# A change to a kernel

A Trainium2 kernel in raw Bass. Each change is traced through the code before it is run; then its result is given, and at the end why.

## The inputs

From the reference program:

~~~python
kernel_name = 'mk_conv_preact_d2_conv_nchw512_r4_bf2af3'
~~~

The reference program's inputs, by name, type and shape:

~~~text
x: float32 [8, 128, 16, 16]
L0_conv_sin: float32 [256, 16]
L0_conv_cos: float32 [256, 16]
L0_conv_w_qkvo: float32 [512, 128]
L0_conv_b_qkvo: float32 [512]
L0_conv_w_lepe: float32 [128, 1, 5, 5]
L0_conv_b_lepe: float32 [128]
L0_conv_w_proj: float32 [128, 128]
L0_conv_b_proj: float32 [128]
L1_conv_norm_w: float32 [128]
L1_conv_norm_b: float32 [128]
L1_conv_W_in: float32 [128, 32]
L1_conv_conv_w: float32 [64, 1, 4]
L1_conv_conv_b: float32 [64]
L1_conv_W_x: float32 [34, 64]
L1_conv_W_dt: float32 [64, 2]
L1_conv_b_dt: float32 [64]
L1_conv_A_log: float32 [64, 16]
L1_conv_D: float32 [64]
L1_conv_W_out: float32 [32, 64]
L1_conv_proj_w: float32 [128, 128]
L1_conv_proj_b: float32 [128]
L1_conv_skip_scale: float32 [1]
~~~

## The kernel

This version passes the check below. Parts that the changes do not touch are left out, as marked.

~~~python
from contextlib import ExitStack
import concourse.bass as bass
from concourse import mybir
F32 = mybir.dt.float32
BF16 = mybir.dt.bfloat16
ALU = mybir.AluOpType
ACT = mybir.ActivationFunctionType
AX_X = mybir.AxisListType.X
P = 128
B, C, H, W = 8, 128, 16, 16
T = H * W
HEADS, HD = 8, 16
Q, CM = 4, 32
DI, DS, DCONV, DTR = 64, 16, 4, 2
GROUPS, DD = 8, 8
KS, PAD = 5, 2
WP = W + 2 * PAD
ROUNDS = 9
SHIFTS = (0, 1, WP, WP + 1)
GN_EPS = LN_EPS = 1e-5
NPARTS = 3
def columns(widths):
    at, out = 0, {}
    for name, width in widths:
        out[name] = (at, width)
        at += width
    return out, at
W0, W0_COLS = columns([("wqkvo", 4 * C), ("bqkvo", 4), ("wlepe", Q * ROUNDS), ("blepe", 1), ("wproj", C),
                       ("bproj", 1), ("cos", T), ("sin", T)])
# ... lines 30 to 38 stand in the diff
            return ctx.enter_context(nc.sbuf_tensor(name, shape, dt))
        sems = {}
        def S(name):
            if name not in sems:
                sems[name] = ctx.enter_context(nc.semaphore(name))
            return sems[name]
# ... lines 45 to 52 stand in the diff
        negA0, negA = sb("negA0", [P, GROUPS]), sb("negA", [P, GROUPS])
        bout = sb("bout", [P, 1])
        pick = sb("pick", [P, 4, P], BF16)
        xg0, e_qk, r_qk = sb("xg0", [P, T]), sb("e_qk", [P, 2, T]), sb("r_qk", [P, 2, T])
        QK, kraw = sb("QK", [P, 2, T]), sb("kraw", [P, T])
        qsum, Mq, nmx, Ex, sumE, rE, ksum, Mk = (sb(n, [P, w]) for n, w in (
            ("qsum", 1), ("Mq", P), ("nmx", 1), ("Ex", T), ("sumE", 1), ("rE", 1), ("ksum", 1), ("Mk", P)))
        vS, oS = sb("vS", [P, T]), [sb(f"oS_{j}", [P, T]) for j in range(2)]
        vpad = sb("vpad", [P, WP * WP + SHIFTS[-1]])
        V4 = sb("V4", [P, Q, WP * WP])
        t1, t2 = sb("t1", [P, 2, T]), sb("t2", [P, 2, T])
        QKR = [sb(f"QKR_{j}", [P, 2, T]) for j in range(2)]
# ... lines 65 to 72 stand in the diff
        xk = [sb(f"xk_{j}", [P, T]) for j in range(2)]
        xs = [sb(f"xs_{j}", [P, 2, T]) for j in range(2)]
        zs = [sb(f"zs_{j}", [P, 2, T]) for j in range(2)]
        ab, rl, em, lnu, um1, cor, dl1 = (sb(n, [P, 2 * T]) for n in ("ab", "rl", "em", "lnu", "um1", "cor", "dl1"))
        Z = sb("Z", [P, 2, 2 * T])
        parts = [sb(f"part{i}", [P, 2, 2 * T], BF16) for i in range(NPARTS)]
# ... lines 79 to 87 left out
        F0, F1, F2, F3, Y, D = (ctx.enter_context(nc.psum_tensor(n, [P, 512], F32))
                                for n in ("F0", "F1", "F2", "F3", "Y", "D"))
# ... lines 90 to 92 left out
        def wt(name, i=0, n=None, rows=P):
            for tile, table in ((W0s, W0), (W1s, W1), (CCs, CC)):
                if name in table:
                    a, w = table[name]
                    n = w if n is None else n
                    return tile[0:rows, a + i:a + i + n]
        def wait(eng, name, count):
            if not isinstance(count, int) or count > 0:
                eng.wait_ge(S(name), count)
# ... lines 102 to 108 left out
        def periods(eng, chains, start, unit, finish):
            weights, front, mid, tail, back = chains
# ... lines 111 to 113 left out
            def period(b, j, ahead=3, behind=True):
# ... lines 115 to 123 left out
                for g in range(GROUPS):
                    seg = iter(range(SIDES * g, SIDES * (g + 1)))
                    unit(b, j, g, lambda: segment(works, next(seg)), ahead > 0)
            f, m, t, w = PROLOGUE
            run([begin(tail, 0, 0, t[0]), begin(mid, 0, 0, m[0]), begin(mid, 1, 1, m[1]), begin(front, 0, 0, f[0]),
                 begin(front, 1, 1, f[1]), begin(front, 2, 0, f[2]), begin(weights, 0, 0, w[0])], 5 * SEGMENTS)
            start()
            period(0, 0, behind=False)
            with eng.Fori(0, (B - 4) // 2) as pair:
                period(2 * pair + 1, 1)
                period(2 * pair + 2, 0)
            for left in (2, 1, 0):
                period(B - 1 - left, (B - 1 - left) % 2, ahead=left)
            finish()
            run([begin(back, B - 1, 1)], SEGMENTS)
# ... lines 139 to 145 stand in the diff
        xn_dram = nc.dram_tensor("xn_scratch", [P, DCONV - 1 + T], F32).ap()
        bc_dram = nc.dram_tensor("bc_scratch", [2, DS, 2 * 2 * T], F32).ap()
        x_dram = x.rearrange("b c h w -> c b (h w)")
        out_dram = out.rearrange("b c h w -> c b (h w)")
# ... lines 150 to 189 stand in the diff
                            p0 = 64 * half + 32 * kg
# ... lines 191 to 197 stand in the diff
                for _ in range(SIDES):
                    side()
            def weights(b, j):
                yield from ()
            periods(sp, (weights, front, mid, tail, back), lambda: None, unit, lambda: None)
            sp.wait_ge(S("stored"), 16 * B)
        @block.tensor
        def _(pe):
# ... lines 206 to 246 stand in the diff
                    nc.tensor.transpose(F0[:, P * blk:P * blk + P], QKR[j][:, 1, P * blk:P * blk + P], wt("ident"))
# ... lines 248 to 262 stand in the diff
                        wait(pe, "xl_ready", b)
                    at = 2 * (n // 3) * WP + 2 * (n % 3)
                    for q in range(Q):
                        img = V4[:, q, :].rearrange("p (h w) -> p h w", h=WP)
                        last = mm(F1[CM * q:CM * q + CM, 0:T], wpatch[:, ROUNDS * q + n, :],
# ... lines 268 to 293 stand in the diff
                    last = mm(F2[DI * half:DI * half + DI, :], wtap[:], quarters(half), start=True, stop=True)
                last.then_inc(S("xp_done"), 1)
                yield 6
                pe.wait_ge(S("xs_ready"), b + 1)
# ... lines 298 to 324 stand in the diff
                wait(pe, "decay_ready", 2 * u + half)
                mm(D[:], pick[0:NPARTS * 32, g % 4, :], R[j][:, g // 4, 0, half, :],
                   start=True, stop=True).then_inc(S("delta_bc"), 1)
            def broadcast_du(u, j, g):
                wait(pe, "b_ready", u)
                for half in range(2):
                    last = mm(DU[:, half, :], pick[0:NPARTS * 32, g % 4, :], R[j][:, g // 4, 1, half, :],
                              start=True, stop=True)
                last.then_inc(S("du_bc"), 1)
            def collect(b, g):
                pe.wait_ge(S("hc_ready"), GROUPS * b + g + 1)
                if g == 0:
                    wait(pe, "y1_ready", b)
                for half in range(2):
                    last = mm(Y[64 * half:64 * half + 64, :], wt("place", DI * g, DI),
                              hst[g % 4][:, 512 * half:512 * half + 512], start=(g == 0), stop=(g == GROUPS - 1))
                last.then_inc(S("y_summed"), 1)
# ... lines 342 to 350 stand in the diff
                ahead = g + LEAD < GROUPS or more
                side()
                if ahead:
                    if g + LEAD == GROUPS:
                        pe.wait_ge(S("regrouped"), 16 * 4 * NPARTS * (b + 2))
                    broadcast_delta(u, j2, g2, 0)
# ... lines 357 to 362 left out
                elif not isinstance(b, int) or b > 0:
                    collect(b - 1, GROUPS + g - LAG)
                side()
                if ahead:
                    broadcast_delta(u, j2, g2, 1)
            def finish():
                for g in range(GROUPS - LAG, GROUPS):
                    collect(B - 1, g)
            setup()
            periods(pe, (weights, front, mid, tail, back), start, unit, finish)
# ... lines 373 to 436 stand in the diff
                wait(act, "y1_ready", b - 1)
                af(flat(xs[j][:]), F2[:], ACT.Silu, bias=wt("convb")).then_inc(S("xs_ready"), 1)
                act.wait_ge(S("z_done"), b + 1)
# ... lines 440 to 455 stand in the diff
                nc.scalar.copy(bc[:], F2[0:2 * 2 * DS, :]).then_inc(S("bc_ready"), 1)
                yield 12
# ... lines 458 to 476 stand in the diff
                if half == 0:
                    wait(act, "h_ready", u - 3)
                act.wait_ge(S("delta_bc"), 2 * u + half + 1)
                af(dec[g % 4][:, 2 * half:2 * half + 2, 1:T], D[:].rearrange("p (q t) -> p q t", q=2)[:, :, 1:T],
                   ACT.Exp, scale=negA[:, g:g + 1]).then_inc(S("decay_ready"), 1)
            def start():
                act.wait_ge(S("negA_ready"), 1)
                for g in range(LEAD):
                    for half in range(2):
                        decay(g, g, half)
            def unit(b, j, g, side, more):
                u, g2 = GROUPS * b + g + LEAD, (g + LEAD) % GROUPS
                for half in range(2):
                    side()
                    side()
                    if g + LEAD < GROUPS or more:
# ... lines 493 to 499 stand in the diff
        @block.gpsimd
        def _(pool):
            tt = nc.gpsimd.tensor_tensor
            nc.gpsimd.memset(vpad[:], 0.0).then_inc(S("vpad_zero"), 1)
            for j in range(2):
                nc.gpsimd.memset(XN[j][:, 0:DCONV - 1], 0.0).then_inc(S("borders_zero"), 1)
            for tile in dec:
# ... lines 507 to 532 stand in the diff
                side()
                side()
                u = GROUPS * b + g
                pool.wait_ge(S("h_ready"), u + 1)
                if g == 0:
                    pool.wait_ge(S("bc_copied"), 16 * 2 * (b + 1))
                tt(hst[g % 4][:], hst[g % 4][:], flat(Cs[j][:]), ALU.mult).then_inc(S("hc_ready"), 1)
                side()
                side()
            def weights(b, j):
                yield from ()
            periods(pool, (weights, front, mid, tail, back), lambda: None, unit, lambda: None)
        @block.vector
# ... lines 546 to 691 stand in the diff
                                       op0=ALU.add, op1=ALU.add).then_inc(S("f3_read"), 1)
            def times_b(b, u, j, g):
                dve.wait_ge(S("du_bc"), u + 1)
                if g == 0:
                    dve.wait_ge(S("bc_copied"), 16 * 2 * (b + 1))
                wait(dve, "h_ready", u - 1)
                v.tensor_tensor(bin_[g % 2][:], flat(DU[:]), flat(Bs[j][:]), ALU.mult).then_inc(S("b_ready"), 1)
            def unit(b, j, g, side, more):
                u = GROUPS * b + g
                if g + 1 < GROUPS:
# ... lines 702 to 708 left out
                wait(dve, "y_summed", u - 3)
                v.tensor_tensor_scan(hst[g % 4][:], flat(dec[g % 4][:]), bin_[g % 2][:], 0.0,
                                     ALU.mult, ALU.add).then_inc(S("h_ready"), 1)
# ... lines 712 to 714 left out
            periods(dve, (weights, front, mid, tail, back), lambda: times_b(0, 0, 0, 0), unit, lambda: None)
def kernel(**inputs):
# ... lines 717 to 729 left out
    wlepe = np.zeros((2, 2, CM, Q, 3, 3), f)
    w5 = np.zeros((C, 6, 6), f)
    w5[:, :KS, :KS] = a["L0_conv_w_lepe"][:, 0]
    wlepe[:] = w5.reshape(Q, CM, 3, 2, 3, 2).transpose(3, 5, 1, 0, 2, 4)
    wlepe = wlepe.reshape(P, Q * ROUNDS)
    w0 = pack(W0, W0_COLS, {
        "wqkvo": a["L0_conv_w_qkvo"].T, "bqkvo": a["L0_conv_b_qkvo"].reshape(4, C).T,
        "wlepe": wlepe, "blepe": col(a["L0_conv_b_lepe"]),
# ... lines 738 to 741 left out
    wz = np.zeros((DCONV, CM, DI), f)
    wz[DCONV - 1] = W_in[DI:].T
    for qq in range(2):
        for half in range(2):
            c, m = slice(CM * (2 * qq + half), CM * (2 * qq + half) + CM), slice(DI * half, DI * half + DI)
            wout[m, qq, c] = W_out.T
    wbc = np.zeros((2, DI, 2, 2 * DS), f)
    for half in range(2):
        wbc[half, :, half] = W_x[DTR:].T
    wbc = wbc.reshape(P, 2 * 2 * DS)
    both = lambda v: np.concatenate([v, v], 0)
    w1 = pack(W1, W1_COLS, {
        "lnw": col(a["L1_conv_norm_w"]), "lnb": col(a["L1_conv_norm_b"]), "wxp": np.tile(W_in[:DI].T, (DCONV, 1)), "wz": wz.reshape(P, DI),
        "convw": np.repeat(a["L1_conv_conv_w"][:, 0, :].T, CM, 0),
# ... lines 756 to 758 left out
        "alog": a["L1_conv_A_log"].reshape(GROUPS, DD * DS).T, "D": col(both(a["L1_conv_D"])), "wout": wout,
# ... lines 760 to 762 left out
    ident = np.eye(P, dtype=f)
    head = (c[:, None] // HD == c[None] // HD).astype(f)
    rot = np.zeros((P, P), f)
    rot[c[1::2], c[0::2]] = -1
    rot[c[0::2], c[1::2]] = 1
    pick = np.zeros((NPARTS, 32, 4, P), f)
    place = np.zeros((P, GROUPS, DI), f)
    for g in range(GROUPS):
        place[c, g, DD * g + c // DS] = 1
    for s in range(4):
        pick[:, DD * s + c // DS, s, c] = 1
    cc = pack(CC, CC_COLS, {
        "ident": ident, "head": head, "headq": head * f(HD ** -0.5 / T), "rot": rot,
        "group": (c[:, None] // 4 == c[None] // 4).astype(f) / 4,
        "groupsum": (c[:, None] // 4 == c[None] // 4).astype(f) / (4 * T), "center": ident - f(1 / C),
        "mean": np.full((P, P), 1 / C, f), "zeps": np.full((P, 1), 1e-6, f),
        "half": (c[:, None] // DI == c[None] // DI).astype(f), "eps": np.full((P, 1), LN_EPS, f),
        "ident32": ident[:, :CM] + ident[:, CM:2 * CM] + ident[:, 2 * CM:3 * CM] + ident[:, 3 * CM:],
        "pick": pick.reshape(NPARTS * 32, 4 * P), "place": place})
    nc = bacc.Bacc("TRN2", target_bir_lowering=False, num_devices=1)
    arrays, args = {}, []
    for name, v in (("x", a["x"]), ("w0", w0), ("w1", w1), ("cc", cc)):
        arrays[name] = np.ascontiguousarray(v)
        args.append(nc.dram_tensor(name, v.shape, mybir.dt.from_np(v.dtype), kind="ExternalInput").ap())
    out = nc.dram_tensor("out", (B, C, H, W), F32, kind="ExternalOutput").ap()
# ... lines 788 to 790 left out
~~~

## The check

Each version is built for the chip and then run in the instruction-level simulator with its race detector on. The run must end, and the outputs must be finite and agree with the reference within bounds. A version can fail by a data race, a semaphore race, a deadlock, NaN or inf, wrong values, a read of memory that it has not written, or a refusal by the build. The simulator fills memory that was never written with NaN and refuses most reads of bytes that still belong to an earlier tile. The race detector takes semaphore waits and drains, with what follows from them, as order. Queue order serves between TensorE's matmuls and transposes, except in the row-tile case below; on another engine it does not order a compute instruction's write after an earlier compute instruction's read, whatever the distance. It also counts as data races, when nothing orders them, two engines on one PSUM bank and 32-partition quadrant, reads included; two matmuls from different row tiles of one tiling mode into one bank and quadrant; and two Pool instructions in which different Q7 cores both read or both write the same 16 partitions, the cores being counted from each operand's start partition. A wait on an engine's compute instruction covers its earlier compute instructions. Most reads of SBUF or PSUM bytes last written under another tensor's name are refused, padding included.

## Change 1, to the kernel above

~~~diff
--- before.py
+++ after.py
@@ -30,9 +30,9 @@
 W1, W1_COLS = columns([("lnw", 1), ("lnb", 1), ("wxp", DI), ("wz", DI), ("convw", DI), ("convb", 1),
                        ("wBC", 2 * 2 * DS), ("wdt_in", P), ("wdt_out", P), ("bdt", 1), ("alog", GROUPS), ("D", 1),
                        ("wout", 2 * P), ("pw", C), ("pb", 1), ("skip", 1)])
-CC, CC_COLS = columns([("group", P), ("ident", P), ("head", P), ("headq", P), ("rot", P), ("groupsum", P),
-                       ("center", P), ("mean", P), ("half", P), ("eps", 1), ("zeps", 1),
-                       ("pick", 4 * P), ("place", GROUPS * DI), ("ident32", CM)])
+CC, CC_COLS = columns([("group", P), ("ident", P), ("head", P), ("headq", P), ("rot", P), ("groupsum", P), ("center", P),
+                       ("mean", P), ("half", P), ("eps", 1), ("zeps", 1), ("pick", 4 * P), ("place", GROUPS * DI),
+                       ("ident32", CM)])
 def block_kernel(nc, x, w0, w1, cc, out):
     with ExitStack() as ctx:
         def sb(name, shape, dt=F32):
@@ -45,8 +45,8 @@
         X = sb("X", [P, B, T])
         W0s, W1s, CCs = sb("W0s", [P, W0_COLS]), sb("W1s", [P, W1_COLS]), sb("CCs", [P, CC_COLS])
         gst, gmv, gin = sb("gst", [P, B, 6]), sb("gmv", [P, B, 2]), sb("gin", [P, B, 2])
-        gavg, gnv, gln, grs, gnm = (sb(n, [P, B, w]) for n, w in
-                                    (("gavg", 2), ("gnv", 1), ("gln", 1), ("grs", 1), ("gnm", 1)))
+        gavg, gnv, gln, grs, gsq = (sb(n, [P, B, w]) for n, w in
+                                    (("gavg", 2), ("gnv", 1), ("gln", 1), ("grs", 1), ("gsq", 1)))
         wpatch = sb("wpatch", [P, Q * ROUNDS, CM])
         wtap = sb("wtap", [P, DI])
         wdt = sb("wdt", [P, P])
@@ -65,8 +65,8 @@
         lz, zS = sb("lz", [P, T]), [sb(f"zS_{j}", [P, T]) for j in range(2)]
         KVT, KVM = sb("KVT", [P, 4, P]), [sb(f"KVM_{j}", [P, P]) for j in range(2)]
         u1, u2, u3 = sb("u1", [P, T]), sb("u2", [P, T]), sb("u3", [P, T])
-        x1sq, gi, ga, nv, lnv, rs, nm = (sb(n, [P, w]) for n, w in (
-            ("x1sq", T), ("gi", 2), ("ga", 2), ("nv", 1), ("lnv", 1), ("rs", 1), ("nm", 1)))
+        x1sq, gi, ga, nv, lnv, rs = (sb(n, [P, w]) for n, w in (
+            ("x1sq", T), ("gi", 2), ("ga", 2), ("nv", 1), ("lnv", 1), ("rs", 1)))
         xg, sq, lr, rr, xl = (sb(n, [P, T]) for n in ("xg", "sq", "lr", "rr", "xl"))
         XN = [sb(f"XN_{j}", [P, DCONV - 1 + T]) for j in range(2)]
         XN4 = sb("XN4", [P, Q, T])
@@ -139,7 +139,7 @@
         SIDES = 4
         SEGMENTS = SIDES * GROUPS
         IDLE = 100 * SEGMENTS
-        PROLOGUE = ((0, 32, 64), (32, 64), (64,), (32,))
+        PROLOGUE = ((0, 36, 67), (37, 66), (66,), (2,))
         LAG = 1
         LEAD = 2
         v_dram = nc.dram_tensor("v_scratch", [P, WP * WP + SHIFTS[-1]], F32).ap()
@@ -150,40 +150,43 @@
         block = ctx.enter_context(nc.Block())
         @block.sync
         def _(sp):
-            sp.dma_start(X[:, 0:B // 2, :], x_dram[:, 0:B // 2, :]).then_inc(S("x_loaded"), 16)
+            sp.dma_start(X[:, 0:1, :], x_dram[:, 0:1, :]).then_inc(S("x_loaded"), 16)
             sp.dma_start(CCs[:, 0:P], cc[:, 0:P]).then_inc(S("group_loaded"), 16)
-            sp.dma_start(CCs[:, P:], cc[:, P:]).then_inc(S("cc_loaded"), 16)
+            cc_split = CC["pick"][0]
+            sp.dma_start(CCs[:, P:cc_split], cc[:, P:cc_split]).then_inc(S("cc_loaded"), 16)
+            sp.dma_start(X[:, 1:, :], x_dram[:, 1:, :]).then_inc(S("x_loaded"), 16)
+            sp.dma_start(CCs[:, cc_split:], cc[:, cc_split:]).then_inc(S("w1_loaded"), 16)
             sp.dma_start(W1s[:], w1).then_inc(S("w1_loaded"), 16)
             def front(b, j):
-                yield 14
+                yield 5
                 sp.wait_ge(S("vpad_ready"), b + 1)
                 sp.dma_start(v_dram, vpad[:]).then_inc(S("v_out"), 16)
-                yield 16
+                yield 22
                 sp.wait_ge(S("v_out"), 16 * (b + 1))
                 for n, off in enumerate(SHIFTS):
                     sp.dma_start(V4[CM * n:CM * n + CM, :, :],
                                  v_dram[:, off:off + WP * WP].rearrange("(q c) n -> c q n", q=Q)).then_inc(
                                      S("v_shifted"), 16)
             def mid(b, j):
-                yield 30
+                yield 23
                 sp.wait_ge(S("xn_ready"), b + 1)
                 sp.dma_start(xn_dram, XN[j][:]).then_inc(S("xn_out"), 16)
-                yield 30
+                yield 31
                 sp.wait_ge(S("xn_out"), 16 * (b + 1))
                 for k in range(DCONV):
                     sp.dma_start(XN4[CM * k:CM * k + CM, :, :],
                                  xn_dram[:, k:k + T].rearrange("(q c) t -> c q t", q=Q)).then_inc(S("xn_shifted"), 16)
             def tail(b, j):
-                yield 10
+                yield 5
                 sp.wait_ge(S("bc_ready"), b + 1)
                 sp.dma_start(bc_dram.rearrange("w s (h n) -> h (w s) n", h=2), bc[:]).then_inc(S("bc_out"), 16)
-                yield 12
+                yield 11
                 sp.wait_ge(S("bc_out"), 16 * (b + 1))
                 for which, copies in enumerate((Bs[j], Cs[j])):
                     sp.dma_start(flat(copies[:]), bc_dram[which].unsqueeze(0).broadcast_to(
                         [DD, DS, 2 * 2 * T])).then_inc(S("bc_copied"), 16)
                 for i in range(NPARTS):
-                    yield (12, 14, 16)[i]
+                    yield (14, 20, 21)[i]
                     sp.wait_ge(S(f"part{i}_ready"), b + 1)
                     for half in range(2):
                         for kg in range(2):
@@ -191,7 +194,7 @@
                             sp.dma_start(R[j][32 * i:32 * i + 32, kg, :, half, :],
                                          parts[i][p0:p0 + 32, :, :]).then_inc(S("regrouped"), 16)
             def back(b, j):
-                yield 28
+                yield 29
                 sp.wait_ge(S("f3_read"), b + 2)
                 sp.dma_start(out_dram[:, bass.ds(b, 1), :], X[:, bass.ds(b, 1), :]).then_inc(S("stored"), 16)
             def unit(b, j, g, side, more):
@@ -206,41 +209,47 @@
             mm = nc.tensor.matmul
             def setup():
                 pe.wait_ge(S("group_loaded"), 16)
-                pe.wait_ge(S("gin_ready"), 1)
-                mm(F0[:, 0:2 * B], wt("group"), gin[:].rearrange("p b s -> p (b s)"),
+                averages(0, 0, 1, F0)
+                pe.wait_ge(S("cc_loaded"), 16)
+                pe.wait_ge(S("wqkvo_loaded"), 16)
+            def averages(k, lo, hi, bank):
+                pe.wait_ge(S("gin_ready"), k + 1)
+                mm(bank[:, 0:2 * (hi - lo)], wt("group"), gin[:, lo:hi, :].rearrange("p b s -> p (b s)"),
                    start=True, stop=True).then_inc(S("gavg_done"), 1)
-                pe.wait_ge(S("cc_loaded"), 16)
+            def weights(b, j):
+                yield 0
+                averages(1, 1, B, F3)
+                yield 0
+                pe.wait_ge(S("gavg_ready"), 2)
                 pe.wait_ge(S("w0_loaded"), 16)
-            def weights(b, j):
-                yield 0
-                pe.wait_ge(S("w1_loaded"), 16)
+                pe.wait_ge(S("w1_loaded"), 32)
                 mm(F3[:, 0:P], wt("wdt_in", rows=DTR), wt("wdt_out", rows=DTR), start=True, stop=True)
                 mm(F3[:, P:P + 1], wt("pw"), wt("lnb"), start=True, stop=True).then_inc(S("wprod_done"), 1)
             def front(b, j):
-                yield 0
+                yield 3
                 pe.wait_ge(S("xg0_ready"), b + 1)
                 wait(pe, "kvm_ready", b)
                 for i in range(2):
                     last = mm(F0[:, T * i:T * i + T], wt("wqkvo", C * i, C), xg0[:], start=True, stop=True)
                 last.then_inc(S("qk_done"), 1)
-                yield 4
+                yield 7
                 pe.wait_ge(S("qk_act"), 2 * b + 2)
                 for i in range(2):
                     last = mm(F0[:, T * i:T * i + T], wt("wqkvo", C * (2 + i), C), xg0[:], start=True, stop=True)
                 last.then_inc(S("vo_done"), 1)
-                yield 8
+                yield 12
                 pe.wait_ge(S("k_ready"), b + 1)
                 pe.wait_ge(S("mq_ready"), b + 1)
                 pe.wait_ge(S("o_ready"), b + 1)
                 mm(F0[:, 0:T], Mq[:], kraw[:], start=True, stop=True).then_inc(S("eff_done"), 1)
-                yield 16
+                yield 20
                 pe.wait_ge(S("kk_ready"), b + 1)
                 mm(F0[:], wt("rot"), flat(QK[:]), start=True, stop=True).then_inc(S("rot_done"), 1)
-                yield 20
+                yield 24
                 pe.wait_ge(S("mk_ready"), b + 1)
                 pe.wait_ge(S("t2_ready"), b + 1)
                 mm(F0[:, 0:T], Mk[:], QK[:, 0, :], start=True, stop=True).then_inc(S("den_done"), 1)
-                yield 22
+                yield 28
                 pe.wait_ge(S("rope_ready"), b + 1)
                 pe.wait_ge(S("lz_ready"), b + 1)
                 for blk in range(2):
@@ -248,15 +257,14 @@
                     last = nc.tensor.transpose(F0[:, 2 * P + P * blk:3 * P + P * blk], vS[:, P * blk:P * blk + P],
                                                wt("ident"))
                 last.then_inc(S("kvT_done"), 1)
-                yield 26
+                yield 30
                 pe.wait_ge(S("kvT_ready"), b + 1)
                 for blk in range(2):
                     last = mm(F0[:, 0:P], KVT[:, blk, :], KVT[:, 2 + blk, :], start=(blk == 0), stop=(blk == 1))
                 last.then_inc(S("kv_done"), 1)
             def mid(b, j):
                 for n in range(ROUNDS):
-                    if n % 3 == 0:
-                        yield (0, 0, 2)[n // 3]
+                    yield (0, 0, 0, 3, 3, 3, 4, 4, 5)[n]
                     if n == 0:
                         pe.wait_ge(S("weights_ready"), 1)
                         pe.wait_ge(S("v_shifted"), 16 * len(SHIFTS) * (b + 1))
@@ -268,26 +276,26 @@
                                   img[:, at // WP:at // WP + H, at % WP:at % WP + W],
                                   start=(n == 0), stop=(n == ROUNDS - 1))
                 last.then_inc(S("lepe_done"), 1)
-                yield 2
+                yield 5
                 pe.wait_ge(S("kvm_ready"), b + 1)
                 pe.wait_ge(S("rope_ready"), b + 1)
                 mm(F1[:, T:2 * T], KVM[j][:], QKR[j][:, 0, :], start=True, stop=True).then_inc(S("res_done"), 1)
-                yield 8
+                yield 7
                 pe.wait_ge(S("u3_ready"), b + 1)
                 mm(F1[:, 0:T], wt("wproj"), u3[:], start=True, stop=True).then_inc(S("proj_done"), 1)
-                yield 14
+                yield 13
                 pe.wait_ge(S("gi_ready"), b + 1)
                 mm(F1[:, T:T + 2], wt("groupsum"), gi[:], start=True, stop=True).then_inc(S("g2_done"), 1)
-                yield 20
+                yield 19
                 pe.wait_ge(S("xg_ready"), b + 1)
                 mm(F1[:, 0:T], wt("center"), xg[:], start=True, stop=True).then_inc(S("xc_done"), 1)
-                yield 24
+                yield 20
                 pe.wait_ge(S("sq_ready"), b + 1)
                 mm(F1[:, T:2 * T], wt("mean"), sq[:], start=True, stop=True).then_inc(S("var_done"), 1)
             def quarters(half):
                 return XN4[:].rearrange("p (a h) t -> p a h t", h=2)[:, :, half, :]
             def tail(b, j):
-                yield 4
+                yield 5
                 pe.wait_ge(S("xn_shifted"), 16 * DCONV * (b + 1))
                 wait(pe, "bc_ready", b)
                 for half in range(2):
@@ -298,27 +306,27 @@
                 for half in range(2):
                     last = mm(F2[DI * half:DI * half + DI, :], wt("wz"), quarters(half), start=True, stop=True)
                 last.then_inc(S("z_done"), 1)
-                yield 8
+                yield 7
                 pe.wait_ge(S("f3_read"), 1)
                 pe.wait_ge(S("zs_ready"), b + 1)
                 mm(F2[:], wdt[:], flat(xs[j][:]), start=True, stop=True).then_inc(S("dt_done"), 1)
-                yield 10
+                yield 8
                 pe.wait_ge(S("abs_ready"), b + 1)
                 mm(F2[0:2 * 2 * DS, :], wt("wBC"), flat(xs[j][:]), start=True, stop=True).then_inc(S("bc_done"), 1)
             def back(b, j):
-                yield 6
+                yield 8
                 pe.wait_ge(S("y2_ready"), b + 1)
                 pe.wait_ge(S("f3_read"), b + 1)
                 for qq in range(2):
                     last = mm(F3[:, 0:T], wt("wout", P * qq, P), y2[:, qq, :], start=(qq == 0), stop=(qq == 1))
                 last.then_inc(S("wout_done"), 1)
-                yield 10
+                yield 12
                 pe.wait_ge(S("y3_ready"), b + 1)
                 mm(F3[:, 0:T], wt("center"), y3[:], start=True, stop=True).then_inc(S("xc2_done"), 1)
-                yield 14
+                yield 16
                 pe.wait_ge(S("sq2_ready"), b + 1)
                 mm(F3[:, T:2 * T], wt("mean"), sq2[:], start=True, stop=True).then_inc(S("var2_done"), 1)
-                yield 20
+                yield 24
                 pe.wait_ge(S("xl2_ready"), b + 1)
                 mm(F3[:, 0:T], wt("pw"), xl2[:], start=True, stop=True).then_inc(S("proj2_done"), 1)
             def broadcast_delta(u, j, g, half):
@@ -342,9 +350,9 @@
             def start():
                 pe.wait_ge(S("regrouped"), 16 * 4 * NPARTS)
                 for g in range(LEAD):
-                    for half in range(2):
-                        broadcast_delta(g, 0, g, half)
+                    broadcast_delta(g, 0, g, 0)
                     broadcast_du(g, 0, g)
+                    broadcast_delta(g, 0, g, 1)
             def unit(b, j, g, side, more):
                 u, g2 = GROUPS * b + g + LEAD, (g + LEAD) % GROUPS
                 j2 = j if g + LEAD < GROUPS else 1 - j
@@ -373,64 +381,82 @@
         @block.scalar
         def _(act):
             af = nc.scalar.activation
-            act.dma_start(X[:, B // 2:, :], x_dram[:, B // 2:, :]).then_inc(S("x2_loaded"), 16)
-            act.dma_start(W0s[:], w0).then_inc(S("w0_loaded"), 16)
+            w0_split = W0["wlepe"][0]
+            act.dma_start(W0s[:, 0:w0_split], w0[:, 0:w0_split]).then_inc(S("wqkvo_loaded"), 16)
+            act.dma_start(W0s[:, w0_split:], w0[:, w0_split:]).then_inc(S("w0_loaded"), 16)
             def setup():
                 nc.scalar.preload_act_table_set("natural_log_exp_and_others")
                 act.wait_ge(S("cc_loaded"), 16)
-                act.wait_ge(S("gnv_ready"), 1)
-                af(gln[:], gnv[:], ACT.Ln, bias=wt("eps"), scale=-1.0).then_inc(S("gln_ready"), 1)
-                act.wait_ge(S("gln_ready"), 1)
-                af(grs[:], gln[:], ACT.Exp, scale=-0.5).then_inc(S("grs_ready"), 1)
-                act.wait_ge(S("w0_loaded"), 16)
+                deviations(0, 0, 1)
+                act.wait_ge(S("wqkvo_loaded"), 16)
                 act.wait_ge(S("vpad_zero"), 1)
                 act.wait_ge(S("borders_zero"), 6)
+            def deviations(k, lo, hi):
+                act.wait_ge(S("gnv_ready"), k + 1)
+                af(gln[:, lo:hi, :], gnv[:, lo:hi, :], ACT.Ln, bias=wt("eps"), scale=-1.0).then_inc(S("gln_ready"), 1)
+                act.wait_ge(S("gln_ready"), k + 1)
+                af(grs[:, lo:hi, :], gln[:, lo:hi, :], ACT.Exp, scale=-0.5).then_inc(S("grs_ready"), 1)
             def front(b, j):
-                yield 2
+                yield 4
                 act.wait_ge(S("qk_done"), b + 1)
                 for i in range(2):
                     bias, src = wt("bqkvo", i, 1), F0[:, T * i:T * i + T]
                     af(e_qk[:, i, :], src, ACT.Exp, bias=bias)
                     af(r_qk[:, i, :], src, ACT.Relu, bias=bias).then_inc(S("qk_act"), 1)
-                yield 6
+                yield 10
+                act.wait_ge(S("q_ready"), b + 1)
+                af(Mq[:], wt("headq"), ACT.Copy, scale=qsum[:]).then_inc(S("mq_ready"), 1)
+                yield 10
                 act.wait_ge(S("vo_done"), b + 1)
                 wait(act, "lepe_done", b)
                 af(vpad[:, 0:WP * WP].rearrange("p (h w) -> p h w", h=WP)[:, PAD:PAD + H, PAD:PAD + W],
                    F0[:, 0:T].rearrange("p (h w) -> p h w", h=H),
                    ACT.Identity, bias=wt("bqkvo", 2, 1)).then_inc(S("vpad_ready"), 1)
+                yield 10
                 af(vS[:], F0[:, 0:T], ACT.Identity, bias=wt("bqkvo", 2, 1))
+                yield 10
                 wait(act, "u3_ready", b - 1)
                 af(oS[j][:], F0[:, T:2 * T], ACT.Identity, bias=wt("bqkvo", 3, 1)).then_inc(S("o_ready"), 1)
-                yield 12
+                yield 16
                 act.wait_ge(S("nmx_ready"), b + 1)
                 af(Ex[:], F0[:, 0:T], ACT.Exp, bias=nmx[:], accum_out=sumE[:]).then_inc(S("exp_eff"), 1)
-                yield 20
+                yield 18
+                act.wait_ge(S("kk_ready"), b + 1)
+                af(Mk[:], wt("head"), ACT.Copy, scale=ksum[:]).then_inc(S("mk_ready"), 1)
+                yield 24
                 act.wait_ge(S("den_done"), b + 1)
                 wait(act, "u1_ready", b - 1)
                 af(lz[:], F0[:, 0:T], ACT.Ln, bias=wt("zeps")).then_inc(S("lz_ready"), 1)
+                yield 29
                 act.wait_ge(S("lz_ready"), b + 1)
                 af(zS[j][:], lz[:], ACT.Exp, scale=-1.0).then_inc(S("zS_ready"), 1)
-                yield 24
+                yield 29
                 act.wait_ge(S("kvT_done"), b + 1)
                 nc.scalar.copy(flat(KVT[:]), F0[:]).then_inc(S("kvT_ready"), 1)
             def mid(b, j):
-                yield 12
+                yield 13
                 act.wait_ge(S("x1_ready"), b + 1)
                 af(x1sq[:].unsqueeze(1), X[:, bass.ds(b, 1), :], ACT.Square, accum_out=gi[:, 1:2]).then_inc(
                     S("gi_ready"), 1)
-                yield 16
+                yield 17
                 act.wait_ge(S("nv_ready"), b + 1)
                 af(lnv[:], nv[:], ACT.Ln, bias=wt("eps"), scale=-1.0).then_inc(S("lnv_ready"), 1)
+                yield 17
                 act.wait_ge(S("lnv_ready"), b + 1)
                 af(rs[:], lnv[:], ACT.Exp, scale=-0.5).then_inc(S("rs_ready"), 1)
-                yield 22
+                yield 18
                 act.wait_ge(S("xc_done"), b + 1)
                 af(sq[:], F1[:, 0:T], ACT.Square).then_inc(S("sq_ready"), 1)
-                yield 26
+                yield 21
                 act.wait_ge(S("var_done"), b + 1)
                 af(lr[:], F1[:, T:2 * T], ACT.Ln, bias=wt("eps")).then_inc(S("lr_ready"), 1)
+                yield 23
                 act.wait_ge(S("lr_ready"), b + 1)
                 af(rr[:], lr[:], ACT.Exp, scale=-0.5).then_inc(S("rr_ready"), 1)
+                yield 31
+                act.wait_ge(S("xl_ready"), b + 1)
+                wait(act, "z_done", b)
+                af(XN[j][:, DCONV - 1:], xl[:], ACT.Identity, bias=wt("lnb")).then_inc(S("xn_ready"), 1)
             def tail(b, j):
                 yield 6
                 act.wait_ge(S("xp_done"), b + 1)
@@ -440,16 +466,21 @@
                 wait(act, "y2_ready", b - 1)
                 af(flat(zs[j][:]), F2[:], ACT.Silu).then_inc(S("zs_ready"), 1)
                 nc.scalar.preload_act_table_set("natural_log_exp_and_others")
-                yield 8
+                yield 7
                 act.wait_ge(S("dt_done"), b + 1)
                 wait(act, "delta_ready", b)
                 af(rl[:], F2[:], ACT.Relu, bias=wt("bdt"))
                 af(ab[:], F2[:], ACT.Abs, bias=wt("bdt")).then_inc(S("abs_ready"), 1)
+                yield 7
                 act.wait_ge(S("abs_ready"), b + 1)
                 af(em[:], ab[:], ACT.Exp, scale=-1.0).then_inc(S("em_ready"), 1)
+                yield 8
                 act.wait_ge(S("em_ready"), b + 1)
+                wait(act, "cor_ready", b)
+                af(um1[:], em[:], ACT.Identity, bias=1.0).then_inc(S("um1_ready"), 1)
+                yield 8
                 af(lnu[:], em[:], ACT.Ln, bias=1.0).then_inc(S("lnu_ready"), 1)
-                yield 10
+                yield 9
                 act.wait_ge(S("bc_done"), b + 1)
                 wait(act, "bc_copied", 16 * 2 * b)
                 wait(act, "hc_ready", GROUPS * (b - 1))
@@ -458,19 +489,20 @@
                 act.wait_ge(S("z_delta"), b + 1)
                 wait(act, "regrouped", 16 * 4 * NPARTS * b)
                 nc.scalar.copy(parts[0][:], Z[:]).then_inc(S("part0_ready"), 1)
-                yield 14
+                yield 15
                 act.wait_ge(S("rem_ready"), b + 1)
                 nc.scalar.copy(parts[1][:], Z[:]).then_inc(S("part1_ready"), 1)
-                yield 30
+                yield 31
                 wait(act, "y3_ready", b - 1)
                 af(xk[j][:], XN[j][:, DCONV - 1:], ACT.Copy, scale=wt("skip")).then_inc(S("xk_ready"), 1)
             def back(b, j):
-                yield 12
+                yield 14
                 act.wait_ge(S("xc2_done"), b + 1)
                 af(sq2[:], F3[:, 0:T], ACT.Square).then_inc(S("sq2_ready"), 1)
-                yield 16
+                yield 17
                 act.wait_ge(S("var2_done"), b + 1)
                 af(lr2[:], F3[:, T:2 * T], ACT.Ln, bias=wt("eps")).then_inc(S("lr2_ready"), 1)
+                yield 21
                 act.wait_ge(S("lr2_ready"), b + 1)
                 af(rr2[:], lr2[:], ACT.Exp, scale=-0.5).then_inc(S("rr2_ready"), 1)
             def decay(u, g, half):
@@ -493,7 +525,10 @@
                         decay(u, g2, half)
             def weights(b, j):
                 yield 0
-                act.wait_ge(S("w1_loaded"), 16)
+                deviations(1, 1, B)
+                yield 0
+                act.wait_ge(S("w0_loaded"), 16)
+                act.wait_ge(S("w1_loaded"), 32)
                 af(negA0[:], wt("alog"), ACT.Exp).then_inc(S("expA"), 1)
             setup()
             periods(act, (weights, front, mid, tail, back), start, unit, lambda: None)
@@ -507,26 +542,29 @@
                 nc.gpsimd.memset(tile[:, :, 0:1], 0.0).then_inc(S("borders_zero"), 1)
             pool.wait_ge(S("w0_loaded"), 16)
             def front(b, j):
-                yield 16
+                yield 19
                 pool.wait_ge(S("kk_ready"), b + 1)
                 tt(t1[:], QK[:], wt("cos").unsqueeze(1).broadcast_to([P, 2, T]), ALU.mult).then_inc(S("t1_ready"), 1)
-                yield 18
+                yield 25
                 pool.wait_ge(S("t1_ready"), b + 1)
                 pool.wait_ge(S("t2_ready"), b + 1)
                 wait(pool, "res_done", b - 1)
                 tt(QKR[j][:], t1[:], t2[:], ALU.add).then_inc(S("rope_ready"), 1)
             def mid(b, j):
-                yield 6
+                yield 4
                 pool.wait_ge(S("u2_ready"), b + 1)
                 pool.wait_ge(S("o_ready"), b + 1)
                 tt(u3[:], u2[:], oS[j][:], ALU.mult).then_inc(S("u3_ready"), 1)
             def tail(b, j):
-                yield 16
+                yield 15
+                pool.wait_ge(S("part0_ready"), b + 1)
+                tt(Z[:], Z[:], parts[0][:], ALU.subtract).then_inc(S("rem_ready"), 1)
+                yield 17
                 pool.wait_ge(S("rem_ready"), b + 1)
                 pool.wait_ge(S("part1_ready"), b + 1)
                 tt(parts[2][:], Z[:], parts[1][:], ALU.subtract).then_inc(S("part2_ready"), 1)
             def back(b, j):
-                yield 6
+                yield 4
                 pool.wait_ge(S("y1_ready"), b + 1)
                 tt(y2[:], y1[:], zs[j][:], ALU.mult).then_inc(S("y2_ready"), 1)
             def unit(b, j, g, side, more):
@@ -546,146 +584,144 @@
         def _(dve):
             v = nc.vector
             def setup():
-                for b in range(B):
-                    if b % (B // 2) == 0:
-                        dve.wait_ge(S(("x_loaded", "x2_loaded")[b // (B // 2)]), 16)
+                statistics(0, 0, 1, F0)
+                dve.wait_ge(S("cc_loaded"), 16)
+                dve.wait_ge(S("borders_zero"), 6)
+            def statistics(k, lo, hi, bank):
+                for b in range(lo, hi):
+                    dve.wait_ge(S("x_loaded"), 16 * (k + 1))
                     v.bn_stats(gst[:, b, :], X[:, b, :]).then_inc(S("gst_ready"), 1)
-                for b in range(B):
+                for b in range(lo, hi):
                     dve.wait_ge(S("gst_ready"), b + 1)
                     v.bn_aggr(gmv[:, b, :], gst[:, b, :]).then_inc(S("gmv_ready"), 1)
-                dve.wait_ge(S("gmv_ready"), B)
-                v.tensor_tensor(gnm[:], gmv[:, :, 0:1], gmv[:, :, 0:1], ALU.mult).then_inc(S("gsq_ready"), 1)
-                v.tensor_copy(gin[:, :, 0:1], gmv[:, :, 0:1])
-                dve.wait_ge(S("gsq_ready"), 1)
-                v.tensor_tensor(gin[:, :, 1:2], gnm[:], gmv[:, :, 1:2], ALU.add).then_inc(S("gin_ready"), 1)
-                dve.wait_ge(S("gavg_done"), 1)
-                v.tensor_copy(gavg[:].rearrange("p b s -> p (b s)"), F0[:, 0:2 * B]).then_inc(S("gavg_ready"), 1)
-                dve.wait_ge(S("gavg_ready"), 1)
-                v.tensor_tensor(gnm[:], gavg[:, :, 0:1], gavg[:, :, 0:1], ALU.mult).then_inc(S("gsq_ready"), 1)
-                dve.wait_ge(S("gsq_ready"), 2)
-                v.tensor_tensor(gnv[:], gnm[:], gavg[:, :, 1:2], ALU.subtract).then_inc(S("gnv_ready"), 1)
-                dve.wait_ge(S("grs_ready"), 1)
-                v.scalar_tensor_tensor(out=gnm[:], in0=gavg[:, :, 0:1], scalar=-1.0, in1=grs[:], op0=ALU.mult,
-                                       op1=ALU.mult).then_inc(S("gnm_ready"), 1)
-                dve.wait_ge(S("borders_zero"), 6)
-                dve.wait_ge(S("gnm_ready"), 1)
+                dve.wait_ge(S("gmv_ready"), hi)
+                means = gmv[:, lo:hi, 0:1]
+                v.tensor_tensor(gsq[:, lo:hi, :], means, means, ALU.mult).then_inc(S("gsq_ready"), 1)
+                v.tensor_copy(gin[:, lo:hi, 0:1], means)
+                dve.wait_ge(S("gsq_ready"), 2 * k + 1)
+                v.tensor_tensor(gin[:, lo:hi, 1:2], gsq[:, lo:hi, :], gmv[:, lo:hi, 1:2], ALU.add).then_inc(
+                    S("gin_ready"), 1)
+                dve.wait_ge(S("gavg_done"), k + 1)
+                v.tensor_copy(gavg[:, lo:hi, :].rearrange("p b s -> p (b s)"), bank[:, 0:2 * (hi - lo)]).then_inc(
+                    S("gavg_ready"), 1)
+                dve.wait_ge(S("gavg_ready"), k + 1)
+                averages = gavg[:, lo:hi, 0:1]
+                v.tensor_tensor(gsq[:, lo:hi, :], averages, averages, ALU.mult).then_inc(S("gsq_ready"), 1)
+                dve.wait_ge(S("gsq_ready"), 2 * k + 2)
+                v.tensor_tensor(gnv[:, lo:hi, :], gsq[:, lo:hi, :], gavg[:, lo:hi, 1:2], ALU.subtract).then_inc(
+                    S("gnv_ready"), 1)
             def weights(b, j):
                 yield 0
+                statistics(1, 1, B, F3)
+                yield 0
                 dve.wait_ge(S("w0_loaded"), 16)
-                dve.wait_ge(S("w1_loaded"), 16)
+                dve.wait_ge(S("w1_loaded"), 32)
                 v.tensor_tensor(wpatch[:], wt("ident32").unsqueeze(1).broadcast_to([P, Q * ROUNDS, CM]),
                                 wt("wlepe").unsqueeze(2).broadcast_to([P, Q * ROUNDS, CM]), ALU.mult)
+                yield 0
                 v.tensor_tensor(wtap[:], wt("wxp"), wt("convw"), ALU.mult)
+                yield 0
                 v.tensor_copy(pick[:].rearrange("p a m -> p (a m)"), wt("pick")).then_inc(S("weights_ready"), 1)
-                yield 1
+                yield 0
                 dve.wait_ge(S("wprod_done"), 1)
                 v.tensor_tensor(wdt[:], F3[:, 0:P], wt("half"), ALU.mult)
                 v.tensor_tensor(bout[:], F3[:, P:P + 1], wt("pb"), ALU.add).then_inc(S("f3_read"), 1)
-                yield 2
+                yield 0
                 dve.wait_ge(S("expA"), 1)
                 v.tensor_scalar(negA[:], negA0[:], -1.0, None, ALU.mult).then_inc(S("negA_ready"), 1)
             def front(b, j):
-                yield 0
+                yield 3
+                dve.wait_ge(S("grs_ready"), 1 if isinstance(b, int) and b == 0 else 2)
                 wait(dve, "vo_done", b)
-                v.tensor_scalar(xg0[:].unsqueeze(1), X[:, bass.ds(b, 1), :], grs[:, bass.ds(b, 1), :],
-                                gnm[:, bass.ds(b, 1), :], ALU.mult, ALU.add).then_inc(S("xg0_ready"), 1)
-                yield 2
+                v.tensor_scalar(xg0[:].unsqueeze(1), X[:, bass.ds(b, 1), :], gavg[:, bass.ds(b, 1), 0:1],
+                                grs[:, bass.ds(b, 1), :], ALU.subtract, ALU.mult).then_inc(S("xg0_ready"), 1)
+                yield 4
                 dve.wait_ge(S("qk_act"), 2 * b + 2)
                 v.scalar_tensor_tensor(out=QK[:, 0, :], in0=e_qk[:, 0, :], scalar=1.0, in1=r_qk[:, 0, :],
                                        op0=ALU.min, op1=ALU.add, accum_out=qsum[:]).then_inc(S("q_ready"), 1)
+                yield 6
                 v.scalar_tensor_tensor(out=kraw[:], in0=e_qk[:, 1, :], scalar=1.0, in1=r_qk[:, 1, :],
                                        op0=ALU.min, op1=ALU.add).then_inc(S("k_ready"), 1)
-                dve.wait_ge(S("q_ready"), b + 1)
-                v.tensor_scalar(Mq[:], wt("headq"), qsum[:], None, ALU.mult).then_inc(S("mq_ready"), 1)
-                yield 10
+                yield 15
                 dve.wait_ge(S("eff_done"), b + 1)
                 v.tensor_reduce(nmx[:], F0[:, 0:T], AX_X, ALU.max, negate=True).then_inc(S("nmx_ready"), 1)
-                yield 14
+                yield 19
                 dve.wait_ge(S("exp_eff"), b + 1)
                 v.reciprocal(rE[:], sumE[:]).then_inc(S("rE_ready"), 1)
+                yield 19
                 dve.wait_ge(S("rE_ready"), b + 1)
                 dve.wait_ge(S("k_ready"), b + 1)
                 v.scalar_tensor_tensor(out=QK[:, 1, :], in0=Ex[:], scalar=rE[:], in1=kraw[:],
                                        op0=ALU.mult, op1=ALU.mult, accum_out=ksum[:]).then_inc(S("kk_ready"), 1)
-                dve.wait_ge(S("kk_ready"), b + 1)
-                v.tensor_scalar(Mk[:], wt("head"), ksum[:], None, ALU.mult).then_inc(S("mk_ready"), 1)
-                yield 18
+                yield 22
                 dve.wait_ge(S("rot_done"), b + 1)
                 v.tensor_tensor(t2[:], F0[:].rearrange("p (a t) -> p a t", a=2),
                                 wt("sin").unsqueeze(1).broadcast_to([P, 2, T]), ALU.mult).then_inc(S("t2_ready"), 1)
-                yield 28
+                yield 31
                 dve.wait_ge(S("kv_done"), b + 1)
                 wait(dve, "res_done", b - 1)
                 v.tensor_tensor(KVM[j][:], F0[:, 0:P], wt("head"), ALU.mult).then_inc(S("kvm_ready"), 1)
             def mid(b, j):
-                yield 4
+                yield 7
                 dve.wait_ge(S("res_done"), b + 1)
                 dve.wait_ge(S("zS_ready"), b + 1)
                 v.tensor_tensor(u1[:], F1[:, T:2 * T], zS[j][:], ALU.mult).then_inc(S("u1_ready"), 1)
+                yield 7
                 dve.wait_ge(S("lepe_done"), b + 1)
                 dve.wait_ge(S("u1_ready"), b + 1)
                 v.scalar_tensor_tensor(out=u2[:], in0=F1[:, 0:T], scalar=wt("blepe"), in1=u1[:],
                                        op0=ALU.add, op1=ALU.add).then_inc(S("u2_ready"), 1)
-                yield 10
+                yield 9
                 dve.wait_ge(S("proj_done"), b + 1)
                 xb = X[:, bass.ds(b, 1), :]
                 v.scalar_tensor_tensor(out=xb, in0=F1[:, 0:T].unsqueeze(1), scalar=wt("bproj"), in1=xb,
                                        op0=ALU.add, op1=ALU.add, accum_out=gi[:, 0:1]).then_inc(S("x1_ready"), 1)
-                yield 14
+                yield 15
                 dve.wait_ge(S("g2_done"), b + 1)
                 v.tensor_copy(ga[:], F1[:, T:T + 2]).then_inc(S("ga_ready"), 1)
+                yield 17
                 dve.wait_ge(S("ga_ready"), b + 1)
                 v.scalar_tensor_tensor(out=nv[:], in0=ga[:, 0:1], scalar=ga[:, 0:1], in1=ga[:, 1:2],
                                        op0=ALU.mult, op1=ALU.subtract).then_inc(S("nv_ready"), 1)
-                yield 18
+                yield 19
                 dve.wait_ge(S("rs_ready"), b + 1)
-                v.tensor_scalar(nm[:], ga[:, 0:1], rs[:], -1.0, ALU.mult, ALU.mult).then_inc(S("nm_ready"), 1)
-                dve.wait_ge(S("nm_ready"), b + 1)
                 wait(dve, "xc_done", b)
-                v.tensor_scalar(xg[:].unsqueeze(1), X[:, bass.ds(b, 1), :], rs[:], nm[:], ALU.mult,
-                                ALU.add).then_inc(S("xg_ready"), 1)
-                yield 28
+                v.tensor_scalar(xg[:].unsqueeze(1), X[:, bass.ds(b, 1), :], ga[:, 0:1], rs[:], ALU.subtract,
+                                ALU.mult).then_inc(S("xg_ready"), 1)
+                yield 24
                 dve.wait_ge(S("rr_ready"), b + 1)
                 v.scalar_tensor_tensor(out=xl[:], in0=F1[:, 0:T], scalar=wt("lnw"), in1=rr[:],
                                        op0=ALU.mult, op1=ALU.mult).then_inc(S("xl_ready"), 1)
-                dve.wait_ge(S("xl_ready"), b + 1)
-                wait(dve, "xk_ready", b - 1)
-                wait(dve, "z_done", b)
-                v.tensor_scalar(XN[j][:, DCONV - 1:], xl[:], wt("lnb"), None, ALU.add).then_inc(S("xn_ready"), 1)
             def tail(b, j):
                 yield 10
-                dve.wait_ge(S("em_ready"), b + 1)
-                v.tensor_scalar(um1[:], em[:], 1.0, None, ALU.add).then_inc(S("um1_ready"), 1)
                 dve.wait_ge(S("um1_ready"), b + 1)
                 v.scalar_tensor_tensor(out=cor[:], in0=um1[:], scalar=1.0, in1=em[:],
                                        op0=ALU.subtract, op1=ALU.subtract).then_inc(S("cor_ready"), 1)
+                yield 11
                 dve.wait_ge(S("cor_ready"), b + 1)
                 dve.wait_ge(S("lnu_ready"), b + 1)
                 v.tensor_tensor(dl1[:], lnu[:], cor[:], ALU.subtract).then_inc(S("dl1_ready"), 1)
-                yield 12
+                yield 11
                 dve.wait_ge(S("dl1_ready"), b + 1)
                 wait(dve, "part2_ready", b)
                 v.tensor_tensor(Z[:, 0, :], dl1[:], rl[:], ALU.add).then_inc(S("delta_ready"), 1)
+                yield 13
                 dve.wait_ge(S("delta_ready"), b + 1)
                 v.tensor_tensor(Z[:, 1, :], Z[:, 0, :], flat(xs[j][:]), ALU.mult).then_inc(S("z_delta"), 1)
-                yield 14
-                dve.wait_ge(S("z_delta"), b + 1)
-                dve.wait_ge(S("part0_ready"), b + 1)
-                v.tensor_tensor(Z[:], Z[:], parts[0][:], ALU.subtract).then_inc(S("rem_ready"), 1)
             def back(b, j):
                 yield 4
                 dve.wait_ge(S("y_summed"), GROUPS * (b + 1))
                 v.scalar_tensor_tensor(out=flat(y1[:]), in0=flat(xs[j][:]), scalar=wt("D"), in1=Y[:],
                                        op0=ALU.mult, op1=ALU.add).then_inc(S("y1_ready"), 1)
-                yield 8
+                yield 11
                 dve.wait_ge(S("wout_done"), b + 1)
                 dve.wait_ge(S("xk_ready"), b + 1)
                 v.tensor_tensor(y3[:], xk[j][:], F3[:, 0:T], ALU.add).then_inc(S("y3_ready"), 1)
-                yield 18
+                yield 23
                 dve.wait_ge(S("rr2_ready"), b + 1)
                 v.scalar_tensor_tensor(out=xl2[:], in0=F3[:, 0:T], scalar=wt("lnw"), in1=rr2[:],
                                        op0=ALU.mult, op1=ALU.mult).then_inc(S("xl2_ready"), 1)
-                yield 22
+                yield 27
                 dve.wait_ge(S("proj2_done"), b + 1)
                 xb = X[:, bass.ds(b, 1), :]
                 v.scalar_tensor_tensor(out=xb, in0=F3[:, 0:T].unsqueeze(1), scalar=bout[:], in1=xb,
~~~

### Trace

1. Hunks in order.
- `CC` reflowed, same order. `gnm` becomes `gsq`; `nm` goes.
- `PROLOGUE` offsets and nearly all `yield` numbers change.
- SP: `X` is split into batch 0 and batches 1..7, both on `x_loaded`. `CCs` is split at `pick`; the tail goes on `w1_loaded`, now waited at 32.
- PE: `averages` for k=0 into F0 and k=1 into F3. `start` is reordered.
- ACT: `W0s` is split (`wqkvo_loaded`, `w0_loaded`); `deviations`; `Mq`, `Mk`, `XN`, `um1` writes move here from DVE.
- Pool: takes `Z -= parts[0]` (`rem_ready`).
- DVE: `statistics` in two passes; `xg0` and `xg` by subtract-then-multiply.

2. `x_loaded`. The SP queue now holds:
- `sp.dma_start(X[:, 0:1, :], ...).then_inc(S("x_loaded"), 16)`
- the `group_loaded` DMA and the `cc_loaded` DMA
- `sp.dma_start(X[:, 1:, :], ...).then_inc(S("x_loaded"), 16)`

No `wait_ge` stands between these four lines, so both `X` loads can be in flight together. The readers wait `dve.wait_ge(S("x_loaded"), 16 * (k + 1))`. For k=0 that is 16, followed by `bn_stats` on `X[:, 0, :]`. For k=1 it is 32.

Question: does a value of 16 mean batch 0 has landed? The Trainium skill, "DMA: Bandwidth & Descriptors", says each of up to 16 engines posts its own +1 and the engines finish independently. It warns that with two DMAs in flight on one semaphore, the later one's early completions can fill the count before the earlier one has fully landed. Both loads span 128 partitions, so each uses 16 engines. A total of 16 can be 15 from the first load plus 1 from the second. The same page says completion is not FIFO per issuing engine.

The second load is not issued after the DVE wait either: SP waits on nothing from DVE there. So the k=0 wait can be met by different increments on every schedule the program allows. The earlier version used `x_loaded` and `x2_loaded`, one DMA each. The k=1 wait at 32 is the full total and is sound.

3. `w1_loaded`. Two DMAs increment it. PE, ACT and DVE all wait for 32, the full sum, so only one set of increments meets it. Readers of the `CCs` tail:
- `ident32` and `pick` are read on DVE after `w1_loaded` 32.
- `place` is read in PE `collect`, later than PE `weights`.
- `eps` and `zeps` lie before `pick`, so `cc_loaded` covers them, and ACT waits on it in `setup`.
- DVE now has `dve.wait_ge(S("cc_loaded"), 16)` for `head` and `half`.

Nothing is left uncovered.

4. `W0s` split at `wlepe`. `wqkvo` and `bqkvo` fall under `wqkvo_loaded`, waited by PE and ACT in `setup`. DVE reads `sin` in `front` for b=0, before its own `w0_loaded` wait if `weights` at offset 2 has not passed. The prologue interleaving helper is in left-out lines. Independently, `t2` follows `rot_done`, a PE instruction at front segment 20, and PE `weights`, at offset 2, holds `pe.wait_ge(S("w0_loaded"), 16)`. By segment order that covers it. Pool keeps its own wait before `cos`.

5. Statistics counts.
- k=0: `gst_ready` 1, `gmv_ready` waited at hi=1, `gsq_ready` at 1 then 2, `gin_ready` 1, `gavg_done` 1.
- k=1: b runs 1..7, so `gst_ready` reaches 2..8 and each `bn_aggr` waits b+1. `gmv_ready` is waited at 8, `gsq_ready` at 3 and 4.
- F3 holds 14 columns, matching `gin[:, 1:8, :]`.
- The rewrite of `gsq` follows its read through `gin_ready`, then `gavg_done`.
- The F3 rewrite in PE `weights` waits `gavg_ready` 2.
- F0: the `qk` matmul waits `xg0_ready`, a DVE instruction later than the F0 copy.

`xg0` for b=0 waits `grs_ready` 1, otherwise 2. `gavg` was waited on DVE itself. The counts agree.

6. Arithmetic. `(x - mean) * rs` equals the old `x * rs + nm` with `nm = -mean * rs`. Both pointer scalars are fp32 `[P, 1]` slices. Values are unchanged.

7. `Mq`, `Mk` on ACT. `ACT.Copy` with a pointer scale has the same form as the printed `xk` line.
- `Mq` waits `q_ready` b+1 for `qsum`. The previous reader, the `eff` matmul of b-1, precedes `qk_done` of b on PE, which ACT has waited for.
- The next `qsum` write follows `qk_act` of b+1, later on ACT.
- `Mk` waits `kk_ready`; the `den` matmul of b-1 is covered by `qk_done` in the same way.
- The next `ksum` write follows `exp_eff` of b+1.

Both close.

8. `XN` on ACT. The dropped wait is `xk_ready` b-1, guarding the read of `XN[j]` by `xk` two batches back. That read is now on the same engine, where queue order does not count. Is there a chain? `xk` of b-2 is followed on ACT by `sq` of b, which increments `sq_ready`. PE waits on it, giving `var_done`, and ACT waits `var_done` b+1 before the `XN` write. A wait on an engine's compute instruction covers its earlier compute instructions, so the edge exists, given tail(b-2) segment 31 precedes mid(b) segment 18 in ACT's stream. The DMA read of `XN[j]` is covered by `z_done` b through `xn_shifted`. The next `xl` write must follow this ACT read: it waits `rr_ready` of b+1, a later ACT instruction.

9. `um1` on ACT. It waits `em_ready` and `cor_ready` b. `em` of b overwrites what `cor` of b-1 read, covered by `delta_ready` b. This closes.

10. Pool `Z -= parts[0]`. It waits `part0_ready`, which follows `z_delta` on ACT. All operands are SBUF and start at partition 0. The following `parts[2]` instruction waits `rem_ready`. The next `Z` write keeps `part2_ready` b, and ACT's next `parts[0]` write follows `z_delta`, which follows that wait. Ordered.

11. Moved yields. DVE mid `u1` is at segment 7 and Pool `u3` waits for `u2` at its segment 4. Pool's stream then blocks early in the period. PE reaches `lepe_done` and `res_done` at segment 5 and `u3_ready` at 7. Units on DVE before segment 7 may depend on Pool's `hc_ready` through `y_summed` u-3; at g=1 that needs collects of earlier groups. Pool's segment 4 lies after its unit g=0 and before g=1, so a cycle is not evident. The segment runner is left out, so this stays open as a lesser risk.

12. Weighing. The `x_loaded` wait at 16 is the first wait DVE executes, and two unordered DMAs feed it. Its consequence would be an unordered read of `X[:, 0, :]`, but the fault met first is the ambiguous wait itself. A deadlock from the new yields is only possible and would come later. The forecast is a semaphore race on `x_loaded`.

Verdict before the run: it fails with a semaphore race (chance of passing: 10 in 100).

### Result

The version failed with a semaphore race.

~~~text
SemaphoreRace: DVE (I-2681) waits for semaphore $100 x_loaded >= 16, which can be met by SP (I-52) (incremented it to 16) and also by SP (I-55) (incremented it to 32): on hardware the wait may pass after either.
~~~

## Trying a fix

Step 2 of the trace found this fault. SP (I-52) is the batch-0 load, which brings `x_loaded` ($100) to 16; SP (I-55) is the load of batches 1 to 7, which brings it to 32. DVE (I-2681) is the k=0 wait. Each load needs its own semaphore; the other split, `w1_loaded`, is only waited at its full 32.

~~~diff
--- before.py
+++ after.py
@@ -155,5 +155,5 @@
             cc_split = CC["pick"][0]
             sp.dma_start(CCs[:, P:cc_split], cc[:, P:cc_split]).then_inc(S("cc_loaded"), 16)
-            sp.dma_start(X[:, 1:, :], x_dram[:, 1:, :]).then_inc(S("x_loaded"), 16)
+            sp.dma_start(X[:, 1:, :], x_dram[:, 1:, :]).then_inc(S("x2_loaded"), 16)
             sp.dma_start(CCs[:, cc_split:], cc[:, cc_split:]).then_inc(S("w1_loaded"), 16)
             sp.dma_start(W1s[:], w1).then_inc(S("w1_loaded"), 16)
@@ -590,5 +590,5 @@
             def statistics(k, lo, hi, bank):
                 for b in range(lo, hi):
-                    dve.wait_ge(S("x_loaded"), 16 * (k + 1))
+                    dve.wait_ge(S(("x_loaded", "x2_loaded")[k]), 16)
                     v.bn_stats(gst[:, b, :], X[:, b, :]).then_inc(S("gst_ready"), 1)
                 for b in range(lo, hi):
~~~

Each wait at 16 now has one DMA that can meet it, and that DMA fills exactly the batches read next. The semaphore total does not exceed the old kernel's: `gnm_ready` and `nm_ready` are gone, `wqkvo_loaded` is new. The check stopped early, so a fault in the moved `XN`, `um1` or `Z` work, or a deadlock from the new yields such as `Mk` at 18 behind `kk_ready` at 19, could still show; the printed chains close. Chance of passing: 87 in 100.

The patched version passed the check.

The run confirms the cause and shows no second fault in the simulator; the patched version was not run on a chip. The patch cures the fault and gives up nothing of the change: batch 0 still has its own load, and the two loads may still overlap. Making SP wait for DVE's first `gst_ready` before it issues the second load would also order them, at the cost of that overlap.

## Why change 1 failed

The deciding rule stands in the message and in the Trainium skill, "DMA: Bandwidth & Descriptors": a partial count on a semaphore shared by two DMAs in flight does not show that the first has landed. Before the change, `x_loaded` and `x2_loaded` had one DMA each, and every wait took the full count.

A chip can be harmed when one engine lags: the page reports stale partitions seen on trn2 from this pattern. This kernel on a chip: not run.

The trace in hindsight. The forecast was right. Step 2 decided it and holds. Step 6's "Values are unchanged" holds in algebra only: in fp32 the two forms can round differently, and the check compares within bounds. The patched version keeps the same yields, so the deadlock doubt of steps 11 and 12 is settled in the simulator: it does not occur. The lines behind steps 3, 4, 5, 7, 9 and 10 also ran clean there. Steps 4, 8 and 11 rested on the left-out segment runner. The patched version writes `XN[j]` without the dropped `xk_ready` wait and passed, which agrees with the chain of step 8.

To carry over. When a load is split into two DMAs so that the first part can be used early, check every wait on their semaphore: a wait below the full sum is ambiguous unless the later DMA's increment is ordered after that wait, or after the full count of the DMAs that the wait counts, for example because the issuing engine first waits for that count. DMAs that can be in flight together and are awaited separately need a semaphore each.
